# A change to a kernel

A Trainium2 kernel in Tile. Each change is traced through the code before it is run; then its result is given, and at the end why.

## The inputs

From the reference program:

~~~python
kernel_name = 'mk_seq_preln_d1_jaxref_r8_61decb'
_drawn_inputs = setup_inputs
def setup_inputs(seed: int=0):
    np.random.seed(seed)
    _w = jnp.asarray
    def _L0_attn_setup():
        import jax, jax.numpy as jnp
        import numpy as np
        import math
        NH, NKV, D = (32, 8, 128)
        def _alibi_slopes(n):
            cp2 = 2 ** math.floor(math.log2(n))
            base = 2.0 ** (-8.0 / cp2)
            slopes = base ** np.arange(1, cp2 + 1, dtype=np.float32)
            if cp2 != n:
                extra_base = 2.0 ** (-4.0 / cp2)
                extra = extra_base ** np.arange(1, 1 + 2 * (n - cp2), 2, dtype=np.float32)
                slopes = np.concatenate([slopes, extra])
            return slopes.astype(np.float32)
        key = jax.random.key(seed)
        k1, k2, k3 = jax.random.split(key, 3)
        B, S, H = (4, 128, 512)
        qkv_out = NH * D + 2 * NKV * D
        return {'hidden_states': jax.random.normal(k1, (B, S, H), jnp.float32) * 0.02, 'w_qkv': jax.random.normal(k2, (H, qkv_out), jnp.float32) * 0.02, 'w_o': jax.random.normal(k3, (NH * D, H), jnp.float32) * 0.02}
    _L0_attn_in = _L0_attn_setup()
    def _L0_ffn_setup():
        import jax, jax.numpy as jnp
        import numpy as np
        IN_F = 512
        OUT_F = 512
        N_CLUSTERS = 64
        THRESHOLD = 0.01
        TEMPERATURE = 0.1
        BATCH, SEQ = (4, 256)
        key = jax.random.key(seed)
        k1, k2, k3, k4, k5 = jax.random.split(key, 5)
        s = 1.0 / np.sqrt(IN_F)
        return {'input': jax.random.normal(k1, (BATCH, SEQ, IN_F), dtype=jnp.float32), 'weight': jax.random.normal(k2, (OUT_F, IN_F), dtype=jnp.float32) * s, 'bias': jax.random.uniform(k3, (OUT_F,), dtype=jnp.float32, minval=-s, maxval=s), 'centroids': jax.random.normal(k4, (N_CLUSTERS, IN_F), dtype=jnp.float32) * s, 'assignments': jax.random.randint(k5, (OUT_F,), 0, N_CLUSTERS, dtype=jnp.int32)}
    _L0_ffn_in = _L0_ffn_setup()
    _d = {'L0_attn_hidden_states': _L0_attn_in['hidden_states'], 'L0_attn_w_qkv': _L0_attn_in['w_qkv'], 'L0_attn_w_o': _L0_attn_in['w_o'], 'L0_ffn_weight': _L0_ffn_in['weight'], 'L0_ffn_bias': _L0_ffn_in['bias'], 'L0_ffn_centroids': _L0_ffn_in['centroids'], 'L0_ffn_assignments': _L0_ffn_in['assignments']}
    _x0 = _d['L0_attn_hidden_states']
    _d['L0_attn_hidden_states'] = jax.random.normal(jax.random.fold_in(jax.random.key(seed), 1), (8, 256, 512), dtype=_x0.dtype)
    del _x0
    return _d
def setup_inputs(seed=0):
    import zlib
    import numpy as np
    out = dict(_drawn_inputs(seed))
    spreads = {}
    factors = {'L0_ffn_bias': 3.354}
    for name, (base, spread) in spreads.items():
        noise = np.random.default_rng([zlib.crc32(name.encode()), seed]).standard_normal(out[name].shape)
        drawn = base * np.exp(spread * noise) if base else spread * noise
        out[name] = jnp.asarray(drawn.astype(out[name].dtype))
    for name, factor in factors.items():
        out[name] = (out[name] * factor).astype(out[name].dtype)
    return out
~~~

## The kernel

This version passes the check below.

~~~python
import math
from contextlib import ExitStack
import numpy as np
import concourse.bass as bass
import concourse.bacc as bacc
import concourse.tile as tile
from concourse import mybir
from concourse.bass import ts
from concourse.bass_utils import run_bass_kernel_spmd
from concourse.masks import make_identity
from concourse._compat import with_exitstack
F32 = mybir.dt.float32
I32 = mybir.dt.int32
AF = mybir.ActivationFunctionType
ALU = mybir.AluOpType
AX = mybir.AxisListType
PSUM = bass.MemoryType.PSUM
B, S, H = 8, 256, 512
NH, NKV, D = 32, 8, 128
G = NH // NKV
NCL = 64
P = 128
NC_H = H // P
PT_TOK = 2 * S
NPAIR = B // 2
TPP = PT_TOK // P
NT = B * S // P
EPS = 1e-5
THRESHOLD = 0.01
TEMPERATURE = 0.1
MASKED = 3.0e38
X2_BUFS = 8
def alibi_slopes(n):
    base = 2.0 ** (-8.0 / n)
    return [float(s) for s in base ** np.arange(1, n + 1, dtype=np.float32)]
def sqrt_distances():
    k = np.arange(P)[:, None]
    q = np.arange(S)[None, :]
    d = np.where(q >= k, np.sqrt(np.maximum(q - k, 0).astype(np.float32)), np.float32(MASKED))
    return np.ascontiguousarray(d.astype(np.float32))
@with_exitstack
def block_kernel(
    ctx: ExitStack,
    tc: tile.TileContext,
    x: bass.AP,
    w_qkv: bass.AP,
    w_o: bass.AP,
    w_ffn_t: bass.AP,
    ffn_bias: bass.AP,
    centroids_t: bass.AP,
    assignments: bass.AP,
    dist: bass.AP,
    out: bass.AP,
):
    nc = tc.nc
    xf = x.flatten_outer_dims()
    of = out.flatten_outer_dims()
    slopes = alibi_slopes(NH)
    ctx.enter_context(tc.manual_schedule())
    const = ctx.enter_context(tc.tile_pool(name="const", bufs=1))
    wpool = ctx.enter_context(tc.tile_pool(name="w", bufs=1))
    work = ctx.enter_context(tc.tile_pool(name="work", bufs=1))
    small = ctx.enter_context(tc.tile_pool(name="small", bufs=4))
    dram = ctx.enter_context(tc.tile_pool(name="dram", bufs=4, space=bass.MemoryType.DRAM))
    p_acc = ctx.enter_context(tc.tile_pool(name="p_acc", bufs=3, space=PSUM))
    p_long = ctx.enter_context(tc.tile_pool(name="p_long", bufs=1, space=PSUM))
    p_sc = ctx.enter_context(tc.tile_pool(name="p_sc", bufs=2, space=PSUM))
    p_tp = ctx.enter_context(tc.tile_pool(name="p_tp", bufs=1, space=PSUM))
    x2_hbm = [dram.tile([PT_TOK, H], F32, tag=f"x2_hbm{p}", name=f"x2_hbm{p}", bufs=1) for p in range(NPAIR - 2)]
    y_hbm = [dram.tile([PT_TOK, H], F32, tag=f"y_hbm{p}", name=f"y_hbm{p}", bufs=1) for p in range(NPAIR - 2)]
    alibi_hbm = [dram.tile([P, G * S], F32, tag=f"al_hbm{kv}", name=f"al_hbm{kv}", bufs=1) for kv in range(NKV)]
    sub = ALU.subtract
    gp, ve = nc.gpsimd.tensor_tensor, nc.vector.tensor_tensor
    def a_side(raw, s1, s2, s4):
        return dict(A11=raw[0], A12=raw[1], A21=raw[2], A22=raw[3], S1=s1, S2=s2, S3=raw[2], S4=s4)
    def b_side(raw, t1, t2, t4):
        return dict(B11=raw[0], B12=raw[1], B21=raw[2], B22=raw[3], T1=t1, T2=t2, T3=raw[1], T4=t4)
    def a_sums(tt, a, which="S1 S2 S3 S4"):
        for s in which.split():
            if callable(a[s]):
                a[s] = a[s]()
            if s == "S1":
                tt(a["S1"], a["A21"], a["A22"], ALU.add)
            elif s == "S2":
                tt(a["S2"], a["S1"], a["A11"], sub)
            elif s == "S3":
                tt(a["S3"], a["A11"], a["A21"], sub)
            else:
                tt(a["S4"], a["A12"], a["S2"], sub)
    def b_sums(tt, b, which="T1 T2 T3 T4"):
        for s in which.split():
            if callable(b[s]):
                b[s] = b[s]()
            if s == "T1":
                tt(b["T1"], b["B12"], b["B11"], sub)
            elif s == "T2":
                tt(b["T2"], b["B22"], b["T1"], sub)
            elif s == "T3":
                tt(b["T3"], b["B22"], b["B12"], sub)
            else:
                tt(b["T4"], b["B21"], b["T2"], sub)
    FACTORS = {1: ("A11", "B11"), 2: ("A12", "B21"), 3: ("S4", "B22"), 4: ("A22", "T4"),
               5: ("S1", "T1"), 6: ("S2", "T2"), 7: ("S3", "T3")}
    def strassen(name, tag, a, b, pairs, c, n):
        ps = {}
        def product(i, bank, first):
            mms = pairs(a[FACTORS[i][0]], b[FACTORS[i][1]])
            for j, (cols, lhsT, rhs) in enumerate(mms):
                nc.tensor.matmul(bank[:, cols], lhsT=lhsT, rhs=rhs, start=first and j == 0,
                                 stop=j == len(mms) - 1, skip_group_check=True)
        def like(bank, x):
            return bank[:, :n] if len(x.shape) == 2 else bank[:, :n].rearrange("p (e t) -> p e t", e=x.shape[1])
        def step(i):
            if i in (1, 5):
                pool, t = (p_long, tag) if i == 1 else (p_acc, "acc")
                ps[i] = pool.tile([P, 512], F32, tag=t, name=f"ps_{name}{'ac'[i == 5]}")
            if i in (1, 6, 7, 4):
                product(i, ps[1], i == 1)
                x = c[{1: 0, 6: 1, 7: 3, 4: 2}[i]]
                nc.scalar.copy(x, like(ps[1], x))
            elif i == 2:
                bank = p_acc.tile([P, 512], F32, tag="acc", name=f"ps_{name}b")
                product(2, bank, True)
                nc.vector.tensor_add(c[0], c[0], like(bank, c[0]))
            elif i == 5:
                product(5, ps[5], True)
                nc.vector.tensor_add(c[3], c[3], like(ps[5], c[3]))
            else:
                product(3, ps[5], False)
                nc.vector.tensor_add(c[1], c[1], like(ps[5], c[1]))
        return step
    x2 = {}
    def load_x2(t):
        x2[t] = work.tile([P, H], F32, tag="x2", name=f"x2_{t}", bufs=X2_BUFS)
        nc.sync.dma_start(x2[t], xf[ts(t, P), :])
    xn_sb = {}
    wv, wk, wq, wo = {}, {}, {}, {}
    HH = H // 2
    def load_wv(p, half, behind=None):
        w = wpool.tile([P, NC_H, 512], F32, tag="wv", name="wv")
        if behind is not None:
            nc.gpsimd.tensor_copy(w[:, 0, :1], behind[:, 0, :1])
        nc.sync.dma_start(
            w, w_qkv[:, (NH + NKV) * D + half * 512 : (NH + NKV) * D + (half + 1) * 512]
            .rearrange("(c p) n -> p c n", p=P))
        wv[p, half] = [w[:, 2 * k : 2 * k + 2, ts(m, HH)] for m in range(2) for k in range(2)]
    def load_w_ffn():
        w = wpool.tile([P, NC_H, H], F32, tag="wv", name="w_ffn")
        nc.sync.dma_start(w, w_ffn_t.rearrange("(c p) n -> p c n", p=P))
        return w
    def load_wk(p, j):
        w = wpool.tile([P, NC_H, 2 * D], F32, tag="wk", name="wk")
        nc.sync.dma_start(
            w, w_qkv[:, (NH + 2 * j) * D : (NH + 2 * j + 2) * D].rearrange("(c p) n -> p c n", p=P))
        wk[p, j] = [w[:, 2 * k : 2 * k + 2, ts(m, D)] for m in range(2) for k in range(2)]
    def sum_weights(tt, blocks, at, n, which="S1 S2 S3 S4"):
        s = wpool.tile([P, 3, 2, n], F32, tag="e_t", name="e_t")
        blocks[at] = a_side(blocks[at], *(s[:, j] for j in range(3)))
        a_sums(tt, blocks[at], which)
    def load_wq(g):
        kv = g % NKV
        w = wpool.tile([P, NC_H, G * D], F32, tag="wq", name="wq", bufs=2)
        nc.sync.dma_start(
            w, w_qkv[:, kv * G * D : (kv + 1) * G * D].rearrange("(c p) n -> p c n", p=P))
        v = w.rearrange("p (k c) (e m d) -> p k c e m d", k=2, e=2, m=2)
        s = [lambda n=n, b=b: wpool.tile([P, 2, 2, D], F32, tag=f"wq_{n}", name=f"wq_{n}", bufs=b)
             for n, b in (("s1", 2), ("s2", 1), ("s4", 1))]
        wq[g] = a_side([v[:, k, :, :, m, :] for m in range(2) for k in range(2)], *s)
    def load_wo(g):
        kv = g % NKV
        w = wpool.tile([P, 2, 2, 2, HH], F32, tag="wo", name="wo", bufs=2)
        nc.sync.dma_start(
            w.rearrange("p e k n c -> p (e k) (n c)"),
            w_o[kv * G * D : (kv + 1) * G * D, :].rearrange("(h p) n -> p h n", p=P))
        t = [lambda n=n, b=b: wpool.tile([P, 2, HH], F32, tag=f"wo_{n}", name=f"wo_{n}", bufs=b)
             for n, b in (("t1", 2), ("t2", 1), ("t4", 1))]
        wo[g] = b_side([w[:, :, k, n, :] for k in range(2) for n in range(2)], *t)
    for i in range(TPP):
        load_x2(i)
    load_wk(0, 0)
    load_wq(0)
    eps = const.tile([P, 1], F32, name="eps")
    nc.gpsimd.memset(eps, EPS)
    ones = const.tile([P, P], F32, name="ones")
    nc.gpsimd.memset(ones, 1.0)
    ident = const.tile([P, P], F32, name="ident")
    make_identity(nc, ident)
    dist_sb = const.tile([P, S], F32, name="dist_sb")
    nc.gpsimd.dma_start(dist_sb, dist)
    hits_any = const.tile([P, NCL], F32, name="hits_any")
    nc.vector.memset(hits_any, 0.0)
    cent = const.tile([P, NC_H, NCL], F32, name="cent")
    bias_bc = const.tile([P, H], F32, name="bias_bc")
    def norm_stats(*tiles):
        n = len(tiles)
        mv = small.tile([P, 2, 2], F32, tag="mv", name="mv", bufs=2)[:, :n]
        for j, t in enumerate(tiles):
            stats = small.tile([P, 6], F32, tag="stats", name=f"stats_{t}")
            nc.vector.bn_stats(stats, x2[t])
            nc.vector.bn_aggr(mv[:, j], stats)
        return mv, tiles
    def norm_root(found):
        mv, tiles = found
        rstd = small.tile([P, 2], F32, tag="rstd", name="rstd", bufs=2)[:, : len(tiles)]
        nc.scalar.activation(rstd, mv[:, :, 1], AF.Sqrt, bias=eps)
        return mv, tiles, rstd
    def norm_scale(found):
        mv, tiles, rstd = found
        nc.vector.reciprocal(rstd, rstd)
        shift = small.tile([P, 2], F32, tag="shift", name="shift", bufs=2)[:, : len(tiles)]
        nc.vector.scalar_tensor_tensor(shift, mv[:, :, 0], -1.0, rstd, ALU.mult, ALU.mult)
        return tiles, rstd, shift
    def norm_write(found, tags=("xn", "xn")):
        tiles, rstd, shift = found
        for j, t in enumerate(tiles):
            xn = xn_sb[t] = work.tile([P, H], F32, tag=tags[j], name=f"xn_{t}", bufs=2)
            nc.scalar.activation(xn, x2[t], AF.Identity, bias=shift[:, j : j + 1], scale=rstd[:, j : j + 1])
    def normalise(found, tags=("xn", "xn")):
        norm_write(norm_scale(norm_root(found)), tags)
    def transpose_into(dst, xn, t, tp=None, copy=nc.scalar.copy):
        if tp is None:
            tp = p_tp.tile([P, 512], F32, tag="tp", name=f"tpx_{t}")
        for c in range(NC_H):
            nc.tensor.transpose(tp[:, ts(c, P)], xn[:, ts(c, P)], ident)
        copy(dst, tp.rearrange("p (c q) -> p c q", c=NC_H))
    xT = {}
    xB = {}
    def norm_tile(p, i, **kw):
        if i == 0:
            xT[p] = work.tile([P, NC_H, PT_TOK], F32, tag="xT", name="xT", bufs=2)
        t = p * TPP + i
        transpose_into(xT[p][:, :, ts(i, P)], xn_sb[t], t, **kw)
    def sum_x(p, which):
        if p in xB:
            b_sums(ve, xB[p], which)
            return
        s = work.tile([P, 3, 2, S], F32, tag="xT_t", name="xT_t")
        xB[p] = b_side([xT[p][:, 2 * k : 2 * k + 2, ts(n, S)] for k in range(2) for n in range(2)],
                       *(s[:, j] for j in range(3)))
        b_sums(ve, xB[p], which)
    kT_sb, qT_sb, v_sb = {}, {}, {}
    def project_v(p, half, i):
        if i == 0:
            v_sb[p, half] = work.tile([P, TPP, 512], F32, tag="v", name="v", bufs=2)
        v = v_sb[p, half]
        return strassen("v", "aw", wv[p, half], xB[p],
                        lambda w, x: [(slice(0, HH), x[:, c, ts(i, P)], w[:, c, :]) for c in range(2)],
                        [v[:, n * 2 + i, ts(m, HH)] for m in range(2) for n in range(2)], HH)
    def project_k(p, j):
        kT = kT_sb[p, j] = work.tile([P, 2, PT_TOK], F32, tag="kT", name="kT", bufs=2)
        return strassen("k", "aw", wk[p, j], xB[p],
                        lambda w, x: [(slice(0, S), w[:, c, :], x[:, c, :]) for c in range(2)],
                        [kT[:, m, ts(n, S)] for m in range(2) for n in range(2)], S)
    def project_q(g):
        qT = qT_sb[g] = work.tile([P, G, PT_TOK], F32, tag="qT", name="qT", bufs=2)
        v = qT.rearrange("p (e m) t -> p e m t", m=2)
        return strassen("q", "aq", wq[g], xB[g // NKV],
                        lambda w, x: [(ts(e, S), w[:, c, e, :], x[:, c, :]) for e in range(2) for c in range(2)],
                        [v[:, :, m, ts(n, S)] for m in range(2) for n in range(2)], 512)
    bias_sb = {}
    def alibi_bias(g):
        p, kv = divmod(g, NKV)
        t = bias_sb[g] = work.tile([P, G, S], F32, tag="alibi", name="alibi", bufs=2)
        if p == 0:
            for h in range(G):
                nc.gpsimd.tensor_scalar(t[:, h, :], dist_sb, -slopes[kv * G + h], None, ALU.mult)
            nc.sync.dma_start(alibi_hbm[kv], t.rearrange("p h q -> p (h q)"))
        else:
            nc.sync.dma_start(t.rearrange("p h q -> p (h q)"), alibi_hbm[kv])
    K0, K1 = G * S, G * P
    J0, J1 = K0 // 32, K1 // 32
    s_sb, inv_sb, bc_sb = {}, {}, {}
    def scores(u, i):
        g, bb = divmod(u, 2)
        qT, kT = qT_sb[g], kT_sb[g // NKV, g % NKV // 2][:, g % 2, :]
        t0 = bb * S
        bias = bias_sb[g]
        if i == 0:
            s_sb[u] = work.tile([P, K0 + K1], F32, tag="s", name="s", bufs=3)
        s = s_sb[u]
        sc = p_sc.tile([P, 512], F32, tag="sc", name="sc")
        if i < 2:
            hh = 2 * i
            nc.tensor.matmul(sc, lhsT=kT[:, t0 : t0 + P], rhs=qT[:, hh : hh + 2, t0 : t0 + S],
                             start=True, stop=True)
            nc.vector.scalar_tensor_tensor(
                s[:, hh * S : (hh + 2) * S], sc, D ** -0.5,
                bias[:, hh : hh + 2, :].rearrange("p h q -> p (h q)"), ALU.mult, ALU.add)
        else:
            nc.tensor.matmul(sc, lhsT=kT[:, t0 + P : t0 + S], rhs=qT[:, :, t0 + P : t0 + S],
                             start=True, stop=True)
            nc.vector.scalar_tensor_tensor(
                s[:, K0:].rearrange("p (h q) -> p h q", h=G), sc.rearrange("p (h q) -> p h q", h=G),
                D ** -0.5, bias[:, :, :P], ALU.mult, ALU.add)
    def over_keys(s, r, which, op):
        a, b = which * J0, 2 * J0 + which * J1
        first, second = r[:, a : a + J0], r[:, b : b + J1]
        nc.vector.tensor_reduce(first, s[:, :K0].rearrange("p (j q) -> p j q", q=32), AX.X, op, apply_transpose=True)
        nc.vector.tensor_reduce(second, s[:, K0:].rearrange("p (j q) -> p j q", q=32), AX.X, op, apply_transpose=True)
        late = first.rearrange("p (h i) -> p h i", h=G)[:, :, 4:8]
        nc.vector.tensor_tensor(late, late, second.rearrange("p (h i) -> p h i", h=G), op)
    def over_quadrants(u, r, has_max, has_sum):
        lo, hi = (0 if has_max else J0), (2 * J0 if has_sum else J0)
        tp = p_tp.tile([P, 512], F32, tag="tp", name="tp_r")
        nc.tensor.transpose(tp[:hi, :P], r[:, :hi], ident)
        row = small.tile([2 * J0, 32], F32, tag="row", name="row", bufs=2)
        for on, a, op in ((has_max, 0, ALU.max), (has_sum, J0, ALU.add)):
            if on:
                nc.vector.tensor_reduce(row[a : a + J0], tp[a : a + J0, :P].rearrange("j (c q) -> j q c", q=32),
                                        AX.X, op)
        if has_sum:
            nc.vector.reciprocal(row[J0:], row[J0:])
        hbm = dram.tile([2 * J0, 32], F32, tag="row_hbm", name="row_hbm")
        nc.sync.dma_start(hbm[lo:hi], row[lo:hi])
        for on, i in ((has_max, 0), (has_sum, 1)):
            if on:
                if i == 0 or u == 0:
                    bc_sb[u] = work.tile([P, 2, G, S], F32, tag="bc", name="bc")
                to = bc_sb[min(u, NU - 1)][:, i if u < NU else 0]
                if i == 1:
                    inv_sb[u - 1] = to
                nc.sync.dma_start(to.rearrange("p h q -> p (h q)"),
                                  hbm[ts(i, J0)].rearrange("j q -> (j q)").partition_broadcast(P))
    def subtract_max(u, i):
        s, mx = s_sb[u], bc_sb[u][:, 0]
        if i == 0:
            k0 = s[:, :K0].rearrange("p (h q) -> p h q", h=G)
            gp(k0, k0, mx, sub)
        else:
            k1 = s[:, K0:].rearrange("p (h q) -> p h q", h=G)
            ve(k1, k1, mx[:, :, P:], sub)
    o_sb = {}
    def attend(u, e):
        g, bb = divmod(u, 2)
        p, kv = divmod(g, NKV)
        v = v_sb[p, kv // 4]
        vc = ts(kv % 4, D)
        i0 = bb * 2
        pT, inv = s_sb[u], inv_sb[u]
        if e == 0:
            oT = work.tile([P, 2, 2, 2, P], F32, tag="oT", name="oT")
            o_s = work.tile([P, 3, 2, P], F32, tag="o_s", name="o_s")
            o_sb[u] = oT, a_side([oT[:, :, k, m, :] for m in range(2) for k in range(2)],
                                 *(o_s[:, j] for j in range(3)))
        oT = o_sb[u][0]
        hh = 2 * e
        av = p_acc.tile([P, 512], F32, tag="acc", name="av")
        av3 = av.rearrange("p (h q) -> p h q", h=2)
        nc.tensor.matmul(av, lhsT=v[:, i0, vc], rhs=pT[:, hh * S : (hh + 2) * S], start=True, stop=False)
        nc.tensor.matmul(av3[:, :, P:S], lhsT=v[:, i0 + 1, vc],
                         rhs=pT[:, K0 + hh * P : K0 + (hh + 2) * P].rearrange("p (h q) -> p h q", h=2),
                         start=False, stop=True)
        ve(oT[:, e].rearrange("p k m q -> p k (m q)"), av3, inv[:, hh : hh + 2, :], ALU.mult)
    late_adds = []
    def project_out(u):
        direct = u == NU - 1
        g, bb = divmod(u, 2)
        a, b = o_sb[u][1], wo[g]
        t = g // NKV * TPP + bb * 2
        c11, c12, c21, c22 = (x2[t + m][:, ts(n, HH)] for m in range(2) for n in range(2))
        snap = None if direct else work.tile([P, 3, HH], F32, tag="snap", name="snap")
        ps = {}
        def product(i, bank, first):
            x, y = a[FACTORS[i][0]], b[FACTORS[i][1]]
            for e in range(2):
                nc.tensor.matmul(bank[:, :HH], lhsT=x[:, e, :], rhs=y[:, e, :], start=first and e == 0,
                                 stop=e == 1, skip_group_check=True)
        def step(i):
            if i in (1, 6, 7, 4):
                if i == 1:
                    ps[1] = p_long.tile([P, 512], F32, tag="aw", name="ps_oa")
                product(i, ps[1], i == 1)
                if i == 4:
                    nc.vector.tensor_add(c21, c21, ps[1][:, :HH])
                else:
                    j, c = {1: (0, c11), 6: (1, c12), 7: (2, c22)}[i]
                    if direct:
                        nc.vector.tensor_add(c, c, ps[1][:, :HH])
                        return
                    nc.scalar.copy(snap[:, j], ps[1][:, :HH])
                    late_adds.append((c, snap[:, j]))
            elif i == 2:
                bank = p_acc.tile([P, 512], F32, tag="acc", name="ps_ob")
                product(2, bank, True)
                nc.vector.tensor_add(c11, c11, bank[:, :HH])
            else:
                if i == 5:
                    ps[5] = p_acc.tile([P, 512], F32, tag="acc", name="ps_oc")
                product(i, ps[5], i == 5)
                c = c22 if i == 5 else c12
                nc.vector.tensor_add(c, c, ps[5][:, :HH])
        return step
    def flush_adds():
        for c, s in late_adds:
            gp(c, c, s, ALU.add)
        late_adds.clear()
    y_sb, xnT_sb, stores = {}, {}, []
    def ffn_transpose(t, tag="xnT", **kw):
        xnT_sb[t] = work.tile([P, NC_H, P], F32, tag=tag, name=f"xnT_{tag}")
        transpose_into(xnT_sb[t], xn_sb[t], t, **kw)
    ffn_sb = {}
    SPLIT = (1, 2, 3)
    def ffn_logits_product(t):
        xnT = xnT_sb[t]
        lg = p_sc.tile([P, 512], F32, tag="sc", name="lg")
        for c in range(NC_H):
            nc.tensor.matmul(lg[:, :NCL], lhsT=xnT[:, c, :], rhs=cent[:, c, :],
                             start=c == 0, stop=c == NC_H - 1)
        ffn_sb[t] = lg
    def ffn_max(t):
        lg = ffn_sb[t]
        nmax = small.tile([P, 1], F32, tag="cmax", name="cmax")
        nc.vector.tensor_reduce(nmax, lg[:, :NCL], AX.X, ALU.max, negate=True)
        nc.vector.tensor_scalar(nmax, nmax, 1.0 / TEMPERATURE, None, ALU.mult)
        ffn_sb[t] = lg, nmax
    def ffn_logits(t):
        ffn_logits_product(t)
        ffn_max(t)
    def ffn_exp(t):
        lg, nmax = ffn_sb[t]
        e = small.tile([P, NCL], F32, tag="e", name="e", bufs=3)
        esum = small.tile([P, 1], F32, tag="esum", name="esum")
        nc.scalar.activation(e, lg[:, :NCL], AF.Exp, bias=nmax, scale=1.0 / TEMPERATURE, accum_out=esum)
        ffn_sb[t] = e, esum
    def ffn_dense(t, w_ffn):
        xnT = xnT_sb[t]
        ps = p_acc.tile([P, 512], F32, tag="acc", name="ps_f")
        for c in range(NC_H):
            nc.tensor.matmul(ps, lhsT=xnT[:, c, :], rhs=w_ffn[:, c, :],
                             start=c == 0, stop=c == NC_H - 1)
        y_sb[t] = ps
    def ffn_bias_add(t, y=None):
        if y is None:
            y = work.tile([P, H], F32, tag="y", name="y", bufs=2)
        nc.vector.tensor_add(y, y_sb[t], bias_bc)
        y_sb[t] = y
    def ffn_hits(t):
        e, esum = ffn_sb[t]
        nc.vector.reciprocal(esum, esum)
        nc.vector.tensor_scalar(e, e, esum, THRESHOLD, ALU.mult, ALU.is_gt)
        nc.vector.tensor_tensor(hits_any, hits_any, e, ALU.max)
    def ffn_qsel(t):
        qsel = small.tile([P, 1], F32, tag="qsel", name="qsel")
        nc.vector.tensor_reduce(qsel, ffn_sb[t][0], AX.X, ALU.max)
        ffn_sb[t] = qsel
    def ffn_end(t):
        p, i = divmod(t, TPP)
        y, qsel = y_sb[t], ffn_sb[t]
        if t in SPLIT:
            nc.vector.tensor_scalar(y, y, qsel, None, ALU.mult)
        else:
            nc.vector.scalar_tensor_tensor(y, y, qsel, x2[t], ALU.mult, ALU.add)
        if p < NPAIR - 2:
            stores.append((y_hbm[p][ts(i, P), :], y))
            stores.append((x2_hbm[p][ts(i, P), :], x2[t]))
    NG = NPAIR * NKV
    NU = 2 * NG
    SPP = 2 * NKV
    onehot = const.tile([NCL, H], F32, name="onehot")
    def load_assignments():
        asg = work.tile([NCL, H], I32, tag="y", name="asg", bufs=2)
        nc.sync.dma_start(asg, assignments.partition_broadcast(NCL))
        return asg
    def onehot_of_columns(asg):
        wrap = work.tile([NCL, H], F32, tag="y", name="wrap", bufs=2)
        nc.vector.tensor_copy(onehot, asg)
        nc.vector.tensor_scalar(wrap, onehot, 0.0, float(NCL), ALU.is_lt, ALU.mult)
        nc.vector.tensor_add(onehot, onehot, wrap)
        nc.vector.tensor_scalar(onehot, onehot, 0.0, float(NCL - 1), ALU.max, ALU.min)
        cid_i = const.tile([NCL, 1], I32, name="cid_i")
        nc.gpsimd.iota(cid_i, pattern=[[0, 1]], base=0, channel_multiplier=1)
        cid = const.tile([NCL, 1], F32, name="cid")
        nc.vector.tensor_copy(cid, cid_i)
        nc.vector.tensor_scalar(onehot, onehot, cid, None, ALU.is_equal)
    warm = small.tile([P, 1], F32, tag="qsel", name="warm")
    nc.scalar.activation(warm, eps, AF.Sqrt)
    tp1 = p_sc.tile([P, 512], F32, tag="sc", name="tpx_1")
    tp2 = p_sc.tile([P, 512], F32, tag="sc", name="tpx_2")
    for i in range(14):
        nc.tensor.matmul(tp1[:, :P], lhsT=ones, rhs=ones, start=True, stop=True)
    found01 = norm_stats(0, 1)
    normalise(found01)
    found23 = norm_stats(2, 3)
    norm_tile(0, 0)
    sum_x(0, "")
    found23 = norm_root(found23)
    norm_tile(0, 1, tp=tp1, copy=nc.vector.tensor_copy)
    norm_write(norm_scale(found23), tags=("y", "y"))
    alibi_bias(0)
    sum_weights(gp, wk, (0, 0), D, "S1")
    load_wv(0, 0, wk[0, 0]["S1"])
    a_sums(gp, wk[0, 0], "S2 S3 S4")
    a_sums(gp, wq[0], "S1 S2")
    load_wq(1)
    load_wo(0)
    nc.sync.dma_start(cent, centroids_t.rearrange("(c p) n -> p c n", p=P))
    nc.sync.dma_start(bias_bc, ffn_bias.partition_broadcast(P))
    k, q = project_k(0, 0), project_q(0)
    k(1)
    norm_tile(0, 2, tp=tp2, copy=nc.vector.tensor_copy)
    norm_tile(0, 3)
    k(2)
    sum_x(0, "T1 T2 T3 T4")
    a_sums(gp, wq[0], "S3 S4")
    q(1), q(2), k(6), k(7), k(5), k(4), k(3)
    sum_weights(ve, wv, (0, 0), HH)
    q(6), q(7), q(5), q(4), q(3)
    a_sums(gp, wq[1], "S1 S2 S3")
    w_ffn = None
    y_late = None
    back = []
    last = NT - TPP
    first_late = last - TPP
    found = None
    for u in range(NU + 2):
        g, bb = divmod(u, 2)
        p, kv = divmod(g, NKV)
        slot = u % SPP
        own, old, out_ = u < NU, 0 < u <= NU, u >= 2
        more_q, more_p = own and g + 1 < NG, own and p + 1 < NPAIR
        r = small.tile([P, 2 * (J0 + J1)], F32, tag="r", name="r", bufs=2) if own or old else None
        nothing = lambda i: None
        if own:
            scores(u, 0)
            scores(u, 1)
        flush_adds()
        if bb == 0 and g >= 1:
            b_sums(gp, wo[g - 1], "T2 T4")
        if 0 < u < NU:
            subtract_max(u - 1, 0)
        e, qq = nothing, nothing
        if own and slot in (0, 1, 8, 9):
            e = project_v(p, slot // 8, bb)
        elif own and slot in (3, 7, 11):
            e = project_k(p, (slot + 1) // 4)
        elif more_p and slot == 15:
            e = project_k(p + 1, 0)
        if more_q:
            if bb == 0:
                q = project_q(g + 1)
            qq = q
        ww = {}
        def w(*steps):
            for i in steps:
                if out_:
                    if i == 1:
                        ww[0] = project_out(u - 2)
                    ww[0](i)
        t_ffn = None
        if own and 3 <= slot < 7 and 0 < p < NPAIR - 1:
            t_ffn = (p - 1) * TPP + slot - 3
        if u >= NU - 2:
            t_ffn = first_late + u - (NU - 2)
        def f(part):
            if t_ffn is not None:
                if part == 0:
                    ffn_transpose(t_ffn)
                elif part == 1:
                    ffn_logits(t_ffn)
                    ffn_exp(t_ffn)
                    ffn_dense(t_ffn, w_ffn)
                elif part == 2:
                    ffn_bias_add(t_ffn, y_late[:, t_ffn % TPP, :] if t_ffn >= first_late else None)
                else:
                    ffn_hits(t_ffn)
                    ffn_qsel(t_ffn)
                    ffn_end(t_ffn)
        t_norm = None
        if more_p and slot in (10, 11):
            t_norm = (p + 1) * TPP + 2 * (slot - 10)
        elif own and p > 0 and slot in (2, 4) and p < NPAIR - 1:
            t_norm = (p - 1) * TPP + slot - 2
        elif u in (NU - 3, NU - 1):
            t_norm = (NPAIR - 2) * TPP + u - (NU - 3)
        def norm(part):
            nonlocal found
            if t_norm is not None:
                found = (lambda _: norm_stats(t_norm, t_norm + 1), norm_root, norm_scale, norm_write)[part](found)
        def max_and_old():
            scores(u, 2)
            over_keys(s_sb[u], r, 0, ALU.max)
            if old:
                subtract_max(u - 1, 1)
            if u > 0 and slot in (0, 8):
                a_sums(ve, wv[p, slot // 8], "S3 S4")
        def more_sums():
            if more_p and slot == 14:
                sum_x(p + 1, "T3 T4")
        def exp_old():
            if old:
                nc.scalar.activation(s_sb[u - 1], s_sb[u - 1], AF.Exp)
        def sum_old():
            if old:
                over_keys(s_sb[u - 1], r, 1, ALU.add)
        alone = u == 0 or NU - 2 <= u < NU
        def rows_max():
            if alone:
                over_quadrants(u, r, True, False)
        def rows():
            if old:
                over_quadrants(u, r, own and not alone, True)
        def behind_rows():
            f(3)
            norm(2)
            if own and (slot == 7 or slot == 15 and more_p):
                sum_weights(ve, wv, (p, 1) if slot == 7 else (p + 1, 0), HH, "S1 S2")
            if more_p and slot == 13:
                sum_x(p + 1, "T1 T2")
        def av(i):
            if out_:
                attend(u - 2, i)
                if i == 1:
                    a_sums(gp, o_sb[u - 2][1])
        def x(i):
            if more_p and slot in (11, 12):
                norm_tile(p + 1, 2 * (slot - 11) + i)
        if bb == 0 and own:
            qq(1), e(1), max_and_old(), e(2), f(0), av(0), e(6), exp_old(), av(1), more_sums(), rows_max(), f(1), e(7), qq(2)
            if u == 4:
                onehot_of_columns(asg)
            f(2), norm(0), e(5), e(4), qq(6), e(3), x(0), w(1), x(1), sum_old(), w(5, 6), norm(1), qq(7), w(2)
            rows(), behind_rows(), w(7, 3), norm(3), w(4)
        elif u < NU - 1:
            e(1), qq(4), e(2), max_and_old(), f(0), e(6), av(0), exp_old(), e(7), av(1), f(1), e(5), qq(5)
            f(2), norm(0), e(4), e(3), x(0), w(1), x(1), sum_old(), w(5, 6), norm(1), qq(3), w(2)
            rows(), behind_rows(), w(7, 3), norm(3), w(4)
        elif own:
            max_and_old(), f(0), av(0), exp_old(), av(1), rows_max(), f(1)
            f(2), norm(0), w(1), sum_old(), w(5, 6), norm(1), w(2)
            rows(), subtract_max(u, 0), subtract_max(u, 1)
            f(3), norm(2), w(7)
            nc.scalar.activation(s_sb[u], s_sb[u], AF.Exp)
            w(3), norm(3), w(4)
        elif bb == 0:
            sum_old(), av(0), av(1), f(0), rows(), f(1), w(1, 5), f(2), w(6, 2, 7, 3, 4), f(3)
        else:
            av(0), f(0), av(1), f(1)
            normalise(norm_stats(last, last + 1), tags=("y", "y"))
            w(1), f(2), w(2, 5, 6)
            ffn_transpose(last)
            w(3)
            found = norm_root(norm_stats(last + 2))
            ffn_transpose(last + 1, "snap")
            w(7)
            norm_write(norm_scale(found))
            ffn_logits_product(last), ffn_logits_product(last + 1)
            w(4)
        for dst, src in stores:
            nc.sync.dma_start(dst, src)
        stores.clear()
        if bb == 0:
            if own and g + 2 < NG:
                load_wq(g + 2)
            if more_q:
                alibi_bias(g + 1)
                a_sums(gp, wq[g + 1], "S4")
            if slot in (2, 6, 10) and own or more_p and slot == 14:
                sum_weights(gp, wk, (p + (slot == 14), (slot + 2) // 4 % 4), D)
        else:
            if own and g + 2 < NG:
                a_sums(gp, wq[g + 2], "S1 S2 S3")
            if own:
                b_sums(gp, wo[g], "T1 T3")
            if more_q:
                load_wo(g + 1)
        if own and slot in (0, 4, 8):
            load_wk(p, slot // 4 + 1)
        if more_p and slot == 12:
            load_wk(p + 1, 0)
        if own and slot == 1 and 0 < p < NPAIR - 1 or u == NU - 6:
            w_ffn = load_w_ffn()
        if own and slot == (6 if 0 < p < NPAIR - 1 else 4):
            load_wv(p, 1)
        if more_p and slot == 10:
            load_wv(p + 1, 0)
        if more_p and slot == 8:
            for i in range(TPP):
                load_x2((p + 1) * TPP + i)
        if u == 2:
            asg = load_assignments()
        if u == NU - 3:
            y_late = work.tile([P, TPP, H], F32, tag="v", name="y_late", bufs=2)
        if u == NU - 1:
            for i, (tag, pool) in enumerate((("xT", work), ("wq", wpool))):
                both = []
                for hbm in (x2_hbm[i], y_hbm[i]):
                    t = pool.tile([P, TPP, H], F32, tag=tag, name=f"back_{tag}", bufs=2)
                    nc.sync.dma_start(t, hbm.rearrange("(i p) h -> p i h", p=P))
                    both.append(t)
                back.append(both)
            y_last = [work.tile([P, 2, H], F32, tag=tag, name=f"y_{tag}", bufs=2) for tag in ("kT", "alibi")]
    y_of = lambda i: y_last[i // 2][:, i % 2, :]
    ffn_dense(last, w_ffn)
    normalise(norm_stats(last + 3))
    ffn_max(last), ffn_exp(last)
    ffn_max(last + 1), ffn_exp(last + 1)
    ffn_transpose(last + 2, copy=nc.vector.tensor_copy)
    ffn_transpose(last + 3, "o_s", tp=p_acc.tile([P, 512], F32, tag="acc", name="tpx_late"), copy=nc.vector.tensor_copy)
    ffn_logits_product(last + 2), ffn_logits_product(last + 3)
    t_ffn = last - 1
    f(3)
    ffn_hits(last), ffn_qsel(last), ffn_hits(last + 1)
    ffn_max(last + 2), ffn_exp(last + 2)
    ffn_max(last + 3), ffn_exp(last + 3)
    ffn_dense(last + 1, w_ffn)
    ffn_hits(last + 2), ffn_hits(last + 3)
    cnt = p_tp.tile([P, 512], F32, tag="tp", name="cnt")
    nc.tensor.matmul(cnt[:NCL, :P], lhsT=hits_any, rhs=ones, start=True, stop=True)
    csel = work.tile([NCL, P], F32, tag="oT", name="csel")
    nc.vector.tensor_scalar(csel, cnt[:NCL, :P], 0.0, None, ALU.is_gt)
    rsel = p_tp.tile([P, 512], F32, tag="tp", name="rsel")
    nc.tensor.matmul(rsel, lhsT=csel, rhs=onehot, start=True, stop=True)
    for i in (2, 3, 1):
        ffn_qsel(last + i)
    for i in (2, 3):
        nc.scalar.activation(y_of(i), bias_bc, AF.Copy, scale=ffn_sb[last + i])
        gp(y_of(i), y_of(i), x2[last + i], ALU.add)
    ffn_bias_add(last, y_of(0)), ffn_end(last)
    ffn_dense(last + 2, w_ffn)
    rsel_sb = work.tile([P, H], F32, tag="s", name="rsel_sb", bufs=3)
    nc.scalar.copy(rsel_sb, rsel)
    ffn_dense(last + 3, w_ffn)
    ffn_bias_add(last + 1, y_of(1)), ffn_end(last + 1)
    for t in SPLIT:
        xt, yt = back[0][0][:, t, :], back[0][1][:, t, :]
        gp(yt, yt, rsel_sb, ALU.mult)
        gp(xt, xt, yt, ALU.add)
        nc.gpsimd.dma_start(of[ts(t, P), :], xt)
    n = 0
    for t in range(NT):
        if t in SPLIT:
            continue
        p, i = divmod(t, TPP)
        if t >= last + 2:
            nc.vector.scalar_tensor_tensor(y_of(i), y_sb[t], ffn_sb[t], y_of(i), ALU.mult, ALU.add)
        if p < NPAIR - 2:
            xt, yt = back[p][0][:, i, :], back[p][1][:, i, :]
        else:
            xt, yt = x2[t], y_of(i) if t >= last else y_sb[t]
        nc.vector.copy_predicated(xt, rsel.bitcast(I32), yt)
        (nc.sync if n % 2 == 0 else nc.scalar).dma_start(of[ts(t, P), :], xt)
        n += 1
def kernel(**inputs):
    arrays = {
        "x": np.ascontiguousarray(inputs["L0_attn_hidden_states"]),
        "w_qkv": np.ascontiguousarray(inputs["L0_attn_w_qkv"]),
        "w_o": np.ascontiguousarray(inputs["L0_attn_w_o"]),
        "w_ffn_t": np.ascontiguousarray(np.asarray(inputs["L0_ffn_weight"]).T),
        "ffn_bias": np.ascontiguousarray(inputs["L0_ffn_bias"]),
        "centroids_t": np.ascontiguousarray(np.asarray(inputs["L0_ffn_centroids"]).T),
        "assignments": np.ascontiguousarray(inputs["L0_ffn_assignments"]),
        "dist": sqrt_distances(),
    }
    nc = bacc.Bacc("TRN2", target_bir_lowering=False, num_devices=1)
    args = [
        nc.dram_tensor(f"in_{name}", a.shape, mybir.dt.from_np(a.dtype), kind="ExternalInput").ap()
        for name, a in arrays.items()
    ]
    args.append(nc.dram_tensor("out_0", (B, S, H), F32, kind="ExternalOutput").ap())
    with tile.TileContext(nc) as tc:
        block_kernel(tc, *args)
    r = run_bass_kernel_spmd(nc, [{f"in_{name}": a for name, a in arrays.items()}], core_ids=[0])
    return r.results[0]["out_0"]
~~~

## The check

Each version is built for the chip and then run in the instruction-level simulator with its race detector on. The run must end, and the outputs must be finite and agree with the reference within bounds. A version can fail by a data race, a semaphore race, a deadlock, NaN or inf, wrong values, a read of memory that it has not written, or a refusal by the build. The simulator fills memory that was never written with NaN and refuses most reads of bytes that still belong to an earlier tile. Tile gives a tile its slot at its first write; tiles of one tag take their slots in the order in which the code first writes them, while other ready work may be reordered; a deadlock over slots is found when the kernel is built.

## Change 1, to the kernel above

~~~diff
--- before.py
+++ after.py
@@ -416,19 +416,21 @@
     def ffn_logits(t):
         ffn_logits_product(t)
         ffn_max(t)
-    def ffn_exp(t):
+    def ffn_exp(t, e=None):
         lg, nmax = ffn_sb[t]
-        e = small.tile([P, NCL], F32, tag="e", name="e", bufs=3)
+        if e is None:
+            e = small.tile([P, NCL], F32, tag="e", name="e", bufs=3)
         esum = small.tile([P, 1], F32, tag="esum", name="esum")
         nc.scalar.activation(e, lg[:, :NCL], AF.Exp, bias=nmax, scale=1.0 / TEMPERATURE, accum_out=esum)
         ffn_sb[t] = e, esum
-    def ffn_dense(t, w_ffn):
+    def ffn_dense(t, w_ffn, chunks=range(NC_H)):
         xnT = xnT_sb[t]
-        ps = p_acc.tile([P, 512], F32, tag="acc", name="ps_f")
-        for c in range(NC_H):
+        if 0 in chunks:
+            y_sb[t] = p_acc.tile([P, 512], F32, tag="acc", name="ps_f")
+        ps = y_sb[t]
+        for c in chunks:
             nc.tensor.matmul(ps, lhsT=xnT[:, c, :], rhs=w_ffn[:, c, :],
                              start=c == 0, stop=c == NC_H - 1)
-        y_sb[t] = ps
     def ffn_bias_add(t, y=None):
         if y is None:
             y = work.tile([P, H], F32, tag="y", name="y", bufs=2)
@@ -636,6 +638,7 @@
         else:
             av(0), f(0), av(1), f(1)
             normalise(norm_stats(last, last + 1), tags=("y", "y"))
+            ffn_hits(t_ffn), ffn_qsel(t_ffn)
             w(1), f(2), w(2, 5, 6)
             ffn_transpose(last)
             w(3)
@@ -697,25 +700,24 @@
     ffn_transpose(last + 2, copy=nc.vector.tensor_copy)
     ffn_transpose(last + 3, "o_s", tp=p_acc.tile([P, 512], F32, tag="acc", name="tpx_late"), copy=nc.vector.tensor_copy)
     ffn_logits_product(last + 2), ffn_logits_product(last + 3)
-    t_ffn = last - 1
-    f(3)
-    ffn_hits(last), ffn_qsel(last), ffn_hits(last + 1)
     ffn_max(last + 2), ffn_exp(last + 2)
-    ffn_max(last + 3), ffn_exp(last + 3)
-    ffn_dense(last + 1, w_ffn)
-    ffn_hits(last + 2), ffn_hits(last + 3)
+    ffn_max(last + 3), ffn_exp(last + 3, work.tile([P, NCL], F32, tag="kT", name="e_last", bufs=2))
+    ffn_dense(last + 1, w_ffn, (0, 1))
+    for i in range(4):
+        ffn_hits(last + i)
     cnt = p_tp.tile([P, 512], F32, tag="tp", name="cnt")
     nc.tensor.matmul(cnt[:NCL, :P], lhsT=hits_any, rhs=ones, start=True, stop=True)
     csel = work.tile([NCL, P], F32, tag="oT", name="csel")
     nc.vector.tensor_scalar(csel, cnt[:NCL, :P], 0.0, None, ALU.is_gt)
     rsel = p_tp.tile([P, 512], F32, tag="tp", name="rsel")
     nc.tensor.matmul(rsel, lhsT=csel, rhs=onehot, start=True, stop=True)
-    for i in (2, 3, 1):
+    ffn_dense(last + 1, w_ffn, (2, 3))
+    for i in (2, 3, 0):
         ffn_qsel(last + i)
     for i in (2, 3):
         nc.scalar.activation(y_of(i), bias_bc, AF.Copy, scale=ffn_sb[last + i])
         gp(y_of(i), y_of(i), x2[last + i], ALU.add)
-    ffn_bias_add(last, y_of(0)), ffn_end(last)
+    ffn_end(last - 1), ffn_bias_add(last, y_of(0)), ffn_end(last), ffn_qsel(last + 1)
     ffn_dense(last + 2, w_ffn)
     rsel_sb = work.tile([P, H], F32, tag="s", name="rsel_sb", bufs=3)
     nc.scalar.copy(rsel_sb, rsel)
~~~

### Trace

1. Hunks in order.
 - `ffn_exp(t, e=None)`: the caller may supply the output tile. Otherwise tag `e` of `small`, 3 slots.
 - `ffn_dense(..., chunks=range(NC_H))`: the `acc` PSUM tile is made when chunk 0 is present, and the group may be issued in parts.
 - Last loop trip (u = NU+1): `ffn_hits(t_ffn), ffn_qsel(t_ffn)` inserted after `normalise(...)`.
 - Tail: the `t_ffn = last - 1; f(3)` block is gone. `ffn_exp(last + 3, ...)` writes a `kT`-tagged tile `e_last`. `ffn_dense(last + 1)` is split into (0, 1) and (2, 3) around `cnt` and `rsel`. The four hits calls are gathered, the qsel order is 2, 3, 0, then 1, and `ffn_end(last - 1)` is placed before `ffn_bias_add(last, ...)`.

2. Names and indices. NT = 16, TPP = 4, so last = 12 and first_late = 8. At u = NU+1, `t_ffn = first_late + u - (NU - 2)` gives 8 + 3 = 11 = last-1. The removed `f(3)` ran hits, qsel and end on tile 11. Hits and qsel now run inside the trip and end runs in the tail. Does the inserted pair find its inputs? `f(1)` before it runs `ffn_logits` and `ffn_exp(11)`, which sets `ffn_sb[11] = e, esum`. Yes. `ffn_qsel` then replaces the entry by the qsel tile, which `ffn_end(11)` reads.

3. Does `ffn_end(11)` find y? `f(2)` at u = NU+1 runs `ffn_bias_add(11, y_late[:, 3, :])`, which sets `y_sb[11]`. Tile 11 is not in SPLIT, so `scalar_tensor_tensor(y, y, qsel, x2[t], ...)` runs. p = 2 and NPAIR-2 = 2, so no stores are appended. The consumer `copy_predicated` is in the final loop, after the tail. Moved later, the call still precedes its reader.

4. Are all hits in before `cnt`? Tile 11's hits are on VectorE in the last trip. `for i in range(4): ffn_hits(last + i)` covers 12 to 15 and precedes `cnt`. Tiles 0 to 10 are unchanged. Each call needs a tuple in `ffn_sb`; no qsel of 12 to 15 occurs before the loop, so all four tuples are intact.

5. Slots of tag `e` (3). First writes: 11, 12, 13, 14. Tile 14 needs the slot of 11, whose last reader is `ffn_qsel(11)` in the last trip, earlier on VectorE. Tiles 12, 13 and 14 then stay live until their qsels. A fourth live `e` would have waited for `ffn_qsel(12)`, itself behind hits of 15: a cycle. `e_last` takes tile 15 out of that tag, so no such wait exists.

6. Slots of `esum` (4). Order 11, 12, 13, 14, 15. Tile 15 needs the slot of 11, whose last reader is `ffn_hits(11)`, now in the last trip. Tiles 12 to 15 occupy exactly four while all hits wait. With the old placement of hits(11) also ahead, nothing is short. `cmax` (4) is released by each `ffn_exp`, ahead of reuse.

7. Slots of `qsel` (4). Order: 8, 9, 10, 11, then 14, 15, 12, 13. Tiles 14, 15 and 12 take the slots of 8, 9 and 10, whose `ffn_end` ran in `f(3)` of u = NU-2, NU-1 and NU. Tile 13 takes the slot of 11. Is its reader ahead? `ffn_end(last - 1), ffn_bias_add(last, y_of(0)), ffn_end(last), ffn_qsel(last + 1)`: yes, on the same queue, ahead of it. `ffn_end(last + 1)` is written after `ffn_qsel(last + 1)`.

8. Tag `kT` (2 slots). The last projections are (3, 2) and (3, 3). `y_last[0]` is created at u = NU-1 but first written by `ffn_bias_add(last, y_of(0))`; `e_last` is first written by `ffn_exp(last + 3)`, earlier. So `e_last` takes the slot of kT(3, 2) and `y_kT` that of kT(3, 3). Their last readers are the score matmuls, the final ones at u = NU-1, all before the tail. `y_of(2)` and `y_of(3)` lie in the `alibi` tile, so they do not touch this tag. `e_last` is [P, 64] in a [P, 2, 512] slot: no growth. It is F32 SBUF written by ScalarE and read by VectorE, as the old `e` was.

9. The split accumulation. `ps` for tile 13 takes chunk 0 with start, chunk 1, then `cnt` and `rsel` run with start=True, then chunks 2 and 3 with stop on 3. Could the other starts clear tile 13's bits? The Trainium skill's PSUM page says a first matmul clears only its own 2 KiB bank, on the quadrants written. `cnt` and `rsel` are in `p_tp`, `ps` in `p_acc`; two live tiles do not share a bank. The partial sum survives. No engine reads `ps` until `ffn_bias_add(last + 1, ...)`, after chunk 3. The two groups are open in separate banks, so a group check keyed to a bank sees one each.

10. Does an `acc` slot close a cycle? Three slots: `ps_f`(12), `tpx_late`, `ps_f`(13). `ps_f`(14) needs 12 released by `ffn_bias_add(last, ...)`, which is written before `ffn_dense(last + 2)`. `ps_f`(15) can use `tpx_late`'s slot, released by its VectorE copy. That VectorE bias add waits on `ffn_dense(last)`, early on TensorE. No wait points forward.

11. TensorE order: logits 14, 15, dense 13 half, `cnt`, `rsel`, dense 13 rest. `cnt` waits for hits(15), which waits for exp(15) on ScalarE, which waits for max(15) and logits(15), all earlier. `rsel` needs the single `tp` slot, released when `csel` reads `cnt`; `csel` sits on VectorE before any qsel of 12 to 15. VectorE never waits there on dense 13's second half: `ffn_bias_add(last + 1)` comes much later. No cycle.

12. Do operands of the delayed dense 13 survive? Its `xnT` lies in tag `snap`; no later write of that tag exists, since project_out at u = NU+1 handles unit NU-1 as `direct`. `w_ffn` (tag `wv`) is not reloaded. `xnT` of 14 reuses tag `xnT` after `ffn_dense(last)`, unchanged. `o_s` for 15 is untouched.

13. Inserted pair in the last trip: VectorE waits for exp(11) on ScalarE, which is queued before normalise's Sqrt. The following `w(1)` and `f(2)` adds are later. No ScalarE entry before exp(11) depends on the inserted work.

14. Weighing. No step found a fault. The riskiest new access is `e_last` in the `kT` tag beside the already created `y_kT`; it closes because `ffn_bias_add(last, y_of(0))` is written after `ffn_exp(last + 3, ...)` and both old kT tiles have finished readers. The tight qsel slot closes by `ffn_end(last - 1)` preceding `ffn_qsel(last + 1)`. The results are arithmetically the same, so the version is expected to pass.

Verdict before the run: it passes the check (chance of passing: 92 in 100).

### Result

The version passed the check. It also gave the right result on a Trainium2 chip.

## Why change 1 passed

A near version deadlocked:

~~~text
DeadlockException: Deadlock detected!
Tile qsel_8626 (needed by I-8627, InstTensorReduce from kernel.py::446) is waiting for a slot of tag 'qsel' (without tag= or offset=, a tile's tag is its name) of pool 'small' (bufs=4); all of that tag's slots are held by qsel_8471, qsel_8620, qsel_8622, qsel_8624.
Tile ps_f_8642 (needed by I-8643, InstMatmult from kernel.py::432) is waiting for a slot of tag 'acc' of pool 'p_acc' (bufs=3); all of that tag's slots are held by ps_f_8533, ps_f_8597, ps_f_8635.
If the tiles on a line above must be live at the same time, raise bufs= for their tag or give some of them another tag.
  line 762, in kernel: with tile.TileContext(nc) as tc:
~~~

From that version to this one:

~~~diff
--- before.py
+++ after.py
@@ -713,10 +713,10 @@
     nc.tensor.matmul(rsel, lhsT=csel, rhs=onehot, start=True, stop=True)
     ffn_dense(last + 1, w_ffn, (2, 3))
-    for i in (2, 3, 0, 1):
+    for i in (2, 3, 0):
         ffn_qsel(last + i)
     for i in (2, 3):
         nc.scalar.activation(y_of(i), bias_bc, AF.Copy, scale=ffn_sb[last + i])
         gp(y_of(i), y_of(i), x2[last + i], ALU.add)
-    ffn_end(last - 1), ffn_bias_add(last, y_of(0)), ffn_end(last)
+    ffn_end(last - 1), ffn_bias_add(last, y_of(0)), ffn_end(last), ffn_qsel(last + 1)
     ffn_dense(last + 2, w_ffn)
     rsel_sb = work.tile([P, H], F32, tag="s", name="rsel_sb", bufs=3)
~~~

The tightest place is the `qsel` tag of `small`, which has 4 slots. Its first writes run 8, 9, 10, 11, then 14, 15, 12, 13, so tile 13 finds the slots held by 11, 14, 15 and 12, and takes that of tile 11, the first to be released. That slot comes free only when `ffn_end(last - 1)` has read it. In the passing version, `ffn_end(last - 1), ffn_bias_add(last, y_of(0)), ffn_end(last), ffn_qsel(last + 1)` puts the release ahead of the demand on VectorE.

The near version ran `for i in (2, 3, 0, 1)`. Its `ffn_qsel(last + 1)` was queued before `ffn_end(last - 1)`, so it waited for a release behind it on its own queue. The message agrees: `qsel_8626` waits while `qsel_8471`, `qsel_8620`, `qsel_8622` and `qsel_8624` hold the slots; by order these are likely tiles 11, 14, 15 and 12.

The second line follows. `ps_f_8642`, likely tile 15, waits because `ps_f_8533`, likely tile 12, is released by `ffn_bias_add(last, y_of(0))`, behind the stuck write.

The rule that tiles of one tag take slots in the code's order of first writes is stated with the check; the deciding one is that under `tc.manual_schedule()` VectorE issues its instructions in the order written, so `ffn_qsel(last + 1)` holds up `ffn_end(last - 1)` behind it; the message confirms the shortage. The near version gave no program, so nothing of it reached a chip. The passing version was also right on a chip.

The trace in hindsight. Step 7 decided it: tile 13 takes the slot of tile 11, and `ffn_end(last - 1)` stands ahead of `ffn_qsel(last + 1)`.

Step 10 is false in "`ps_f`(14) needs 12 released" and "`ps_f`(15) can use `tpx_late`'s slot". The pairing is the reverse: `tpx_late` is free once its copy is done, so tile 14 takes its slot and tile 15 takes that of tile 12. The message supports this, with `ps_f_8635`, likely tile 14, already holding a slot while `ps_f_8642` waits. The conclusion stands, since `ffn_bias_add(last, y_of(0))` is written before `ffn_dense(last + 3, w_ffn)`.

Step 5 is inexact in "would have waited for `ffn_qsel(12)`": a tile waits for any slot of its tag, and `for i in (2, 3, 0)` writes the qsel of tile 14 first. That qsel too stands behind the hits of tile 15, so the cycle it describes holds.

The result settles the split accumulation of step 9 and the `kT` slot of step 8 for this version.

To carry over. Under `tc.manual_schedule()`, when a change moves a tile's last reader later on an engine's queue, list its tag's first writes in code order and check that the write reusing its slot stands after that reader if it is on the same queue, and if it is on another, that the reader waits for nothing behind that write.
